# A change to a kernel

A Trainium2 kernel in raw Bass. Each change is traced through the code before it is run; then its result is given, and at the end why.

## The inputs

From the reference program:

~~~python
kernel_name = 'mk_gps_d1_gnn_r8_2e20fa'
~~~

The reference program's inputs, by name, type and shape:

~~~text
x: float32 [12500, 256]
src: int32 [212500]
dst: int32 [212500]
edge_weight: float32 [212500]
L0_gnn_W1: float32 [256, 256]
L0_gnn_b1: float32 [256]
L0_gnn_W2: float32 [256, 256]
L0_gnn_b2: float32 [256]
L0_gnn_eps: float32 [1]
L0_mix_w_qkv: float32 [768, 256, 5]
L0_mix_bn_gamma: float32 [768]
L0_mix_bn_beta: float32 [768]
L0_mix_w_dw: float32 [768, 1, 5]
L0_mix_w_pw: float32 [768, 32, 1]
L0_mix_w_res: float32 [256, 512, 1]
L0_mix_b_res: float32 [256]
L0_ffn_attention_mask: float32 [8, 1, 1, 512]
L0_ffn_wr: float32 [256, 1]
L0_ffn_br: float32 [1]
L0_ffn_w1: float32 [256, 1024]
L0_ffn_b1: float32 [1024]
L0_ffn_w2: float32 [1024, 256]
L0_ffn_b2: float32 [256]
~~~

## The kernel

This version passes the check below. Parts that the changes do not touch are left out, as marked.

~~~python
import itertools
from contextlib import ExitStack
import numpy as np
import concourse.bass as bass
from concourse import mybir
ALU = mybir.AluOpType
ACT = mybir.ActivationFunctionType
F32 = mybir.dt.float32
I32 = mybir.dt.int32
BF16 = mybir.dt.bfloat16
AX_X = mybir.AxisListType.X
P = 128
D = 256
C = 2
QC = 6
HID = 1024
HC = HID // P
RING = 18
SEL_RING = 22
LEAD = 12
EARLY_EDGES = 12
WINDOWS = 2
SLOTS = 35
BLOCKS = (0, 7, 10, 15, 19, 24, 27, 35)
QUARTERS = ((0, 10), (7, 19), (15, 27), (24, 35))
LEFT = ((0, 1, 2, 3, 4, 5, 6, 7, 8, 9), (15, 16, 17, 18, 19, 20, 21, 22, 23, 24, 25, 26))
RIGHT = ((10, 11, 12, 13, 14, 7, 8, 9, 15, 16, 17, 18), (27, 28, 29, 30, 31, 32, 33, 34, 24, 25, 26))
G = 7
LN_EPS = 1e-5
TINY = 1e-18
BALL = float(np.float32(1.0 - 1e-5))
AMAX = float(np.arctanh(np.float64(np.float32(1.0 - 1e-5))))
ATT_EPS = 1e-15
BIG = 1.0e6
LOWEST = -3.0e38
def products():
    order = []
    for h in range(2):
        for left, right in itertools.zip_longest(LEFT[h], RIGHT[h]):
            order += [(2 * h + side, k) for side, k in enumerate((left, right)) if k is not None]
    return order
PRODUCTS = products()
STEP_PRODUCTS = len(PRODUCTS)
GATHERS = list(dict.fromkeys(k for _, k in PRODUCTS))
PLACE = {k: n for n, k in enumerate(GATHERS)}
LAST_USE = {k: max(n for n, (_, kk) in enumerate(PRODUCTS) if kk == k) for k in GATHERS}
FIRST_OF = {q: min(n for n, (qq, _) in enumerate(PRODUCTS) if qq == q) for q in range(4)}
LAST_OF = {q: max(n for n, (qq, _) in enumerate(PRODUCTS) if qq == q) for q in range(4)}
FREED = [max(LAST_USE[k] for k in GATHERS[:n + 1]) for n in range(SLOTS)]
class Link:
    def __init__(self, eng, sem, per, i):
        self.eng, self.sem, self.per, self.n, self.i = eng, sem, per, 0, i
    def __call__(self, ins):
        self.n += 1
        ins.then_inc(self.sem, 1)
        self.eng.wait_ge(self.sem, self.i * self.per + self.n)
    def close(self):
        assert self.n == self.per, (self.n, self.per)
def build(nc, a, out):
    x, dst, edges = a["x"], a["dst"], a["edges"]
    N, E = x.shape[0], a["n_edges"]
    NT = -(-N // P)
    NS = NT // 2
    LAST = N - (NT - 1) * P
    ET = -(-E // P)
    EC = -(-ET // P)
    ROWS = EC * P * P
    assert E <= (SLOTS - 1) * P * NS and len(GATHERS) == SLOTS
    TOP = N // 2 - 1
    assert NT % (2 * G) == 0
    with ExitStack() as ctx:
        def sb(name, shape, dt=F32):
            return ctx.enter_context(nc.sbuf_tensor(name, shape, dt))
        def psum(name, shape, dt=F32):
            return ctx.enter_context(nc.psum_tensor(name, shape, dt))
        def sem(name):
            return ctx.enter_context(nc.semaphore(name))
        def dram(name, shape, dt=F32):
            return nc.dram_tensor(name, shape, dt, kind="Internal").ap()
        xn_dram = dram("xn_dram", (NT * P, D))
        tile_ends_dram = dram("tile_ends_dram", (EC, P))
        bounds_dram = dram("bounds_dram", (NT, 2), I32)
        unsorted_dram = dram("unsorted_dram", (P, 1))
        extra_first_dram = dram("extra_first_dram", (1, 2 * NS))
        resident = sb("resident", [P, C * NT * P])
        h0T = resident[:, :].rearrange("p (c n) -> p c n", c=C)
        window = [sb(f"window{b}", [P, SLOTS, 3], I32) for b in range(WINDOWS)]
        window_dst = [sb(f"window_dst{b}", [P, SLOTS]) for b in range(WINDOWS)]
        rings = sb("rings", [P, RING * D + SEL_RING * P // 2])
        msg = [rings[:, D * q:D * (q + 1)] for q in range(RING)]
        H = P // 2
        sel = [rings[:, RING * D + H * q:RING * D + H * (q + 1)] for q in range(SEL_RING)]
        rem_msg = sb("rem_msg", [P, D])
        rem_sel = sb("rem_sel", [P, P])
        rem_edges = sb("rem_edges", [P, 3], I32)
        rem_cols = sb("rem_cols", [P, 8])
        bounds = sb("bounds", [1, 2 * NT], I32)
        ident = sb("ident", [P, P])
        zeros = rem_sel[:, :]
        ones = rem_msg[:, 0:4]
        all_ones = msg[1][:, 0:P]
        iota = sb("iota", [P, 2 * P])
        weights = sb("weights", [P, 17 * D])
        ffn_weights = sb("ffn_weights", [P, 2 * C * HID])
        fb2_row = sb("fb2_row", [P, D])
        fb1 = sb("fb1", [P, HC])
        b2_row = sb("b2_row", [P, D])
        bres_row = sb("bres_row", [P, D])
        wr_row = sb("wr_row", [P, D])
        cols = sb("cols", [P, 64])
        b1_col, br_col, eps_col, eps1_col = cols[:, 0:2], cols[:, 2:3], cols[:, 3:4], cols[:, 4:5]
        gam, bet, wdw = cols[:, 8:14], cols[:, 14:20], cols[:, 20:26]
        bn_a, bn_b = cols[:, 26:32], cols[:, 32:38]
        att_eps_col, tiny_col = cols[:, 38:39], cols[:, 39:40]
        route_w = sb("route_w", [P, NT])
        work = sb("work", [P, 11120])
        def view(base, at, *shape):
            n = 1
            for s in shape:
                n *= s
            v = base[:, at:at + n]
            if len(shape) == 2:
                v = v.rearrange("p (a b) -> p a b", b=shape[1])
            if len(shape) == 3:
                v = v.rearrange("p (a b c) -> p a b c", b=shape[1], c=shape[2])
            return v
        wqkvT = view(weights, 0, C, QC * P)
        mixW = view(weights, 6 * D, QC, P)
# ... lines 129 to 136 left out
        agg_both = banks[3]
        agg = [agg_both[:, h * D:(h + 1) * D] for h in range(2)]
        params_landed = sem("params_landed")
        consts_ready = sem("consts_ready")
# ... lines 141 to 145 left out
        tmp_m = view(resident, C * NT * P - 4 * EC * P, EC * P)
        assert 6 * G * P <= NT * P - 4 * EC * P
        ends = view(msg[0], 0, EC)
        endsT = view(msg[1], 0, P)
        lohi = view(msg[2], 0, 8)
        lohi_i = view(msg[2], 16, 8).bitcast(I32)
        thr = view(msg[2], 32, 2)
        border = [msg[3 + k][:, 0:P] for k in range(2)]
        border_f = [msg[5 + k][:, 0:P] for k in range(2)]
        border_t = [msg[7 + k][:, 0:P] for k in range(2)]
        unsorted_col = msg[2][:, 40:41]
        unsorted_row = msg[0][0:1, 64:64 + P]
# ... lines 158 to 169 left out
        def tables_rows(pool):
            pool.dma_start(rows[:, :, :].bitcast(I32), dst[0:ROWS].rearrange("(c p j) -> p c j", p=P, j=P)
                           ).then_inc(rows_landed, 16)
            pool.dma_start(rows_next[:, :, :].bitcast(I32), dst[1:ROWS + 1].rearrange("(c p j) -> p c j", p=P, j=P)
                           ).then_inc(next_landed, 16)
        def tables_load(pool):
            pool.wait_ge(ends_out, 1)
            pool.dma_start(tile_ends_dram, endsT[:EC, :]).then_inc(ends_stored, 16)
            pool.wait_ge(ends_stored, 16)
            pool.dma_start(ends_bc[:NT], tile_ends_dram.rearrange("c j -> (c j)").partition_broadcast(NT)
                           ).then_inc(ends_landed, 16)
# ... lines 181 to 197 left out
            def load(dst_ap, src_ap):
                pool.dma_start(dst_ap, src_ap).then_inc(params_landed, 16)
# ... lines 200 to 239 left out
        N_CONST = 9
        def counted(eng, s, reg, by=1):
            eng.wait_ge(s, eng.snap(reg, min_val=1, max_val=1 << 20))
            eng.reg_add(reg, reg, by)
        def tables_vector(dve):
            v = nc.vector
            v.memset(att_eps_col, ATT_EPS)
            v.memset(tiny_col, TINY)
        def tables_ends(dve):
            v = nc.vector
            dve.wait_ge(rows_landed, 16)
            v.tensor_copy(rows, rows.bitcast(I32)).then_inc(rows_float, 1)
            dve.wait_ge(rows_float, 1)
            v.tensor_reduce(ends, rows, AX_X, ALU.max).then_inc(ends_ready, 1)
            dve.wait_ge(ends_turned, 1)
            v.tensor_copy(endsT[:EC, :], banks[0][0:EC, 0:P]).then_inc(ends_out, 1)
        def tables_order(dve):
            v = nc.vector
            dve.wait_ge(next_landed, 16)
            v.tensor_tensor(rows, rows, rows_next.bitcast(I32), ALU.is_gt).then_inc(order_compared, 1)
            dve.wait_ge(order_compared, 1)
            v.tensor_reduce(unsorted_col, rows.rearrange("p c j -> p (c j)"), AX_X, ALU.max).then_inc(order_ready, 1)
        def tables_chunks(dve):
            v = nc.vector
            link = Link(dve, bounds_link, 7, 0)
            dve.wait_ge(ends_landed, 16)
            dve.wait_ge(consts_ready, N_CONST)
            for z in range(2):
                link(v.tensor_scalar(tmp_m[:NT], ends_bc[:NT], thr[:NT, z:z + 1], BIG, ALU.is_lt, ALU.mult))
                link(v.tensor_tensor(tmp_m[:NT], tmp_m[:NT], iota_m[:NT], ALU.add))
                link(v.tensor_reduce(lohi[:NT, z:z + 1], tmp_m[:NT], AX_X, ALU.min))
            link(v.tensor_scalar(lohi[:NT, 0:2], lohi[:NT, 0:2], float(ET), None, ALU.min))
            v.tensor_copy(lohi_i[:NT, 0:2], lohi[:NT, 0:2]).then_inc(border_ready, 1)
            link.close()
# ... lines 274 to 296 left out
        EXTRA_LINKS = 35
        marks = view(work, 1792, 33 * NS)[0:1]
        def tables_extra(dve):
# ... lines 300 to 313 left out
            S = by_step[:, 0]
# ... lines 315 to 354 left out
        def tables_tensor(pe):
            pe.wait_ge(ends_ready, 1)
            nc.tensor.transpose(banks[0][0:EC, 0:P], ends, ident[:, :]).then_inc(ends_turned, 1)
        LN_EXP_SET, GELU_SET = 6, 11
        def load_act_set(act, number):
            act.add_instruction(mybir.InstLoadActFuncSet(name=nc.get_next_instruction_name(), act_func_set_id=number,
                                                         engine=mybir.EngineType.Activation, ins=[], outs=[]))
# ... lines 362 to 372 left out
        NG = NT // G
# ... lines 374 to 378 left out
        NORM_LINKS = 8
        var_ready, rsqrt_seed = sem("var_ready"), sem("rsqrt_seed")
        act_norm_link = sem("act_norm_link")
        def norm_cols(h):
            pair = [view(st[h], 56 + 16 * q, 2, 8)[:, :, 0:G] for q in range(3)]
            return pair + [st[h][:, 104 + 8 * q:104 + 8 * q + G] for q in range(4)]
        def newton(v, link, y, x_, t):
            link(v.tensor_tensor(t, y, y, ALU.mult))
            link(v.scalar_tensor_tensor(t, t, -0.5, x_, ALU.mult, ALU.mult))
            link(v.scalar_tensor_tensor(y, t, 1.5, y, ALU.add, ALU.mult))
        def node_rows(t, first, n):
            if isinstance(first, int):
                r = t[first * P:(first + n) * P, :]
            else:
                r = t[bass.ds(first * P, n * P), :]
            return r.rearrange("(t p) d -> p t d", p=P)
        def norm_sync(sp):
            def load(g):
                if g < NG - 1:
                    sp.dma_start(xb[g % 4], node_rows(x, g * G, G)).then_inc(x_landed[g % 4], 16)
                else:
                    sp.dma_start(xb[g % 4][:, 0:G - 1], node_rows(x, g * G, G - 1)).then_inc(x_landed[g % 4], 16)
                    sp.wait_ge(xlast_clear, 1)
                    sp.dma_start(xb[g % 4][0:LAST, G - 1], x[(NT - 1) * P:N, :]).then_inc(x_landed[g % 4], 16)
            def store(g):
                sp.dma_start(node_rows(xn_dram, g * G, G), xnb[g % 2]).then_inc(xn_stored[g % 2], 16)
# ... lines 405 to 473 left out
            def rsqrt_table(g):
                var, y, t = norm_cols(g % 2)[:3]
                link = Link(act, act_norm_link, 1, g)
                act.wait_ge(var_ready, g + 1)
                link(nc.scalar.activation(t, var, ACT.Ln))
                nc.scalar.activation(y, t, ACT.Exp, scale=-0.5).then_inc(rsqrt_seed, 1)
                link.close()
            def log(g):
                num, den, ln, s0 = norm_cols(g % 2)[3:]
                act.wait_ge(ln_in, g + 1)
                nc.scalar.activation(ln, num, ACT.Ln).then_inc(ln_out, 1)
            def scale(g, k):
                s0 = norm_cols(g % 2)[6]
                if k == 0:
                    act.wait_ge(s0_ready, g + 1)
                    if g >= 2:
                        act.wait_ge(gram_used, (g - 1) * G)
                nc.scalar.activation(hb[g % 2][:, k, 0:D], xnb[g % 2][:, k], ACT.Copy, scale=s0[:, k:k + 1]
                                     ).then_inc(h0_ready, 1)
            def copy(g, k):
                act.wait_ge(h0_turned, g * G + k + 1)
                t = g * G + k
                nc.scalar.activation(h0T[:, :, t * P:(t + 1) * P], turn_bank[k].rearrange("p (c n) -> p c n", c=C),
                                     ACT.Copy).then_inc(h0T_ready, 1)
# ... lines 498 to 539 left out
        def bn_scalar(act):
            link = Link(act, act_bn_link, 1, 0)
            act.wait_ge(bn_var_ready, 1)
            link(nc.scalar.activation(bn_t[:, 40:46], bn_t[:, 16:22], ACT.Ln))
            nc.scalar.activation(bn_y, bn_t[:, 40:46], ACT.Exp, scale=-0.5).then_inc(bn_seed, 1)
# ... lines 545 to 603 left out
        def bn_moments(pe):
            pe.wait_ge(gw_read, 1)
            for q in range(QC):
                for c in range(C):
                    ins = nc.tensor.matmul(banks[4][:, q:q + 1], gw[:, c, q * P:(q + 1) * P], ones[:, 0:1],
                                     start=(c == 0), stop=(c == C - 1))
            ins.then_inc(stat_done, 1)
# ... lines 611 to 633 left out
        sq_om = view(work, 9840, D).bitcast(BF16)
        sq_ft = [view(work, at_, P).bitcast(BF16) for at_ in (10096, 6144)]
        mix_s = [view(work, 8448 + 32 * h, 32) for h in range(2)]
        nsq = [m[:, 0:1] for m in mix_s]
# ... lines 638 to 650 left out
        sumk = [m[:, 16:32] for m in mix_s]
        slot_used = sem("slot_used")
        msg_landed = [sem(f"msg_landed{q}") for q in range(RING)]
        sel_ready = sem("sel_ready")
        window_landed = [sem(f"window_landed{b}") for b in range(WINDOWS)]
        dst_ready = sem("dst_ready")
        rem_used, rem_edges_landed, rem_dst_ready, rem_ready, rem_landed = (
# ... lines 658 to 670 left out
        xin_landed, xnin_landed = sem("xin_landed"), sem("xnin_landed")
        base_stored = sem("base_stored")
        x3_turned, x3T_ready, hid_done, hid_read = sem("x3_turned"), sem("x3T_ready"), sem("hid_done"), sem("hid_read")
        y_done, y_read = sem("y_done"), sem("y_read")
        mix_link, tail_link = sem("mix_link"), sem("tail_link")
        SUP_BANK, X3_BANK, W1_BANK, W2_BANK = banks[1], banks[2], banks[1], banks[2]
        H1_BANK, OUT_BANK, FT_BANK = (banks[0], banks[1], banks[0]), (banks[1], banks[2]), (banks[2], banks[1])
        HID_BANK, Y_BANK = [qkv_flat[:, q % 3] for q in range(4)], banks[0]
        FFN_AT, m_next = {}, 0
        for i in range(2, NS):
            if i % 9 != 8:
                FFN_AT[i], m_next = m_next, m_next + 1
        LATE = list(range(m_next, NS))
        ran = lambda i: sum(k <= i for k in FFN_AT)
        def x3_rows(m, h):
            return h0T[:, h, 2 * m * P:2 * (m + 1) * P]
        PE_AT = dict(w1=5, w2=11, qkv=18, outT=22, ft=26, h1=30, late=34, hid=38, y=41)
        DVE_AT = dict(scale=(6, 12), out=(8, 16), c=(15, 22), ft=(17, 36), sup=0, n4=1, f=5, y=6, x=4,
                      combine=(7, 15), rstd=20, tail_out=(25, 30), stage=30)
        def after(eng, s, v):
            if not (isinstance(v, int) and v <= 0):
                eng.wait_ge(s, v)
        def row_range(t, first, n):
            return t[bass.ds(first, n), :] if not isinstance(first, int) else t[first:first + n, :]
        def both_rows(t, i):
            return t[2 * i * P:2 * (i + 1) * P].rearrange("(t p) d -> p t d", p=P)
        def load_xn(eng, i):
            after(eng, sup_ready, i)
            eng.dma_start(xnin_both, both_rows(xn_dram, i)).then_inc(xnin_landed, 16)
        def load_x(eng, j):
            after(eng, w2_read, 2 * j)
            if j < NS - 1:
                eng.dma_start(xin_both, both_rows(x, j)).then_inc(xin_landed, 16)
            else:
                eng.dma_start(xin_both[:, 0], x[(NT - 2) * P:(NT - 1) * P]).then_inc(xin_landed, 16)
                eng.dma_start(xin_both[:LAST, 1], x[(NT - 1) * P:N]).then_inc(xin_landed, 16)
        def store_rows(eng, j):
            eng.wait_ge(out_ready, 2 * j + 2)
            if j < NS - 1:
                eng.dma_start(both_rows(out, j), x2_both).then_inc(base_stored, 16)
            else:
                eng.dma_start(out[(NT - 2) * P:(NT - 1) * P], x2_both[:, 0]).then_inc(base_stored, 16)
                eng.dma_start(out[(NT - 1) * P:N], x2_both[:LAST, 1]).then_inc(base_stored, 16)
        def load_window(eng, i):
            first = eng.value_load(bounds[0:1, 4 * i:4 * i + 1], min_val=0, max_val=ET * P)
            if i >= WINDOWS:
                eng.wait_ge(slot_used, RING + (i - WINDOWS + 1) * STEP_PRODUCTS)
            for k0, k1 in zip(BLOCKS, BLOCKS[1:]):
                eng.dma_start(window[i % WINDOWS][:, k0:k1, :].rearrange("p k c -> p (k c)"),
                              edges[bass.ds(first * 3 + 3 * P * k0, 3 * P * (k1 - k0))].rearrange("(p n) -> p n", p=P)
                              ).then_inc(window_landed[i % WINDOWS], 16)
        WINDOW_DONE = 16 * (len(BLOCKS) - 1)
        def main_sync(sp):
            sp.wait_ge(bounds_landed, 16)
            for i in range(WINDOWS):
                load_window(sp, i)
            sp.wait_ge(extra_ready, 1)
# ... lines 728 to 738 left out
        def main_pool(pool):
# ... lines 740 to 803 left out
            for i in range(NS):
                pool.wait_ge(window_landed[i % WINDOWS], WINDOW_DONE * (i // WINDOWS + 1))
                for n, k in enumerate(GATHERS):
                    G_ = i * SLOTS + n
                    if G_ >= RING:
                        back, m = divmod(G_ - RING, SLOTS)
                        pool.wait_ge(slot_used, RING + back * STEP_PRODUCTS + FREED[m] + 1)
                    else:
                        pool.wait_ge(slot_used, RING)
                    nc.gpsimd.indirect_dma_start(
                        out=msg[G_ % RING][:, :], out_offset=None, in_=xn_dram[:, :],
                        in_offset=bass.IndirectOffsetOnAxis(ap=window[i % WINDOWS][:, k, 0:1], axis=0)
                    ).then_inc(msg_landed[G_ % RING], 16)
                    if n == 0:
                        if i == 0:
# ... lines 819 to 823 left out
        def main_scalar(act):
            s = nc.scalar
            def mix_norms(i, h):
                act.wait_ge(s2_done, i * 2 + (h + 1))
                s.activation(sq_dump, qkv.rearrange("p r i s c -> p (r i s c)"),
                             ACT.Square, accum_out=nsq[h]).then_inc(nsq_ready, 1)
            def mix_s_seed(i, h, link):
                act.wait_ge(nsq_ready, i * 2 + (h + 1))
                link(s.activation(s_t[h], nsq[h], ACT.Ln, bias=tiny_col))
                s.activation(s_y[h], s_t[h], ACT.Exp, scale=-0.5).then_inc(s_seed, 1)
            def mix_v(i, h, link):
                act.wait_ge(s_ready, i * 2 + (h + 1))
                after(act, om_ready, i * 2 + h)
                q_in, k_in, v_in = (qkv[:, role].rearrange("p i s c -> p (i s c)") for role in range(3))
                link(s.activation(om, v_in, ACT.Square, scale=s_col[h], bias=att_eps_col))
                link(s.activation(om, om, ACT.Ln))
                s.activation(ratio, om, ACT.Exp, scale=-1.0)
                s.activation(vs, v_in, ACT.Identity, scale=s_col[h], bias=att_eps_col).then_inc(vs_ready, 1)
                s.activation(v_raw, v_in, ACT.Copy)
                s.activation(rk, k_in, ACT.Relu)
                s.activation(rq, q_in, ACT.Relu).then_inc(v_read, 1)
            def mix_n3(i, h, link):
                act.wait_ge(om_ready, i * 2 + (h + 1))
                link(s.activation(sq_om, om, ACT.Square, accum_out=n3sq[h]))
                link(s.activation(n3_t[h], n3sq[h], ACT.Ln, bias=tiny_col))
                s.activation(n3_y[h], n3_t[h], ACT.Exp, scale=-0.5).then_inc(n3_ready, 1)
            def mix_outT(i, h):
                act.wait_ge(om_turned, i * 2 + (h + 1))
                after(act, ft_done, i * 2 + h)
                s.activation(outT.rearrange("p c n -> p (c n)"), OUT_BANK[h][:, :], ACT.Copy
                             ).then_inc(outT_ready, 1)
            def mix_n4(i, h):
                act.wait_ge(ft_read, i * 2 + (h + 1))
                return s.activation(sq_ft[h], ft[h], ACT.Square, accum_out=n4sq[:, h:h + 1])
            def mix_n4_seed(i, link):
                after(act, w2_done, i)
                link(mix_n4(i, 1))
                link(s.activation(n4_t, n4sq, ACT.Ln, bias=tiny_col))
                s.activation(n4_y, n4_t, ACT.Exp, scale=-0.5).then_inc(n4_ready, 1)
            def mix_exp(i):
                act.wait_ge(n4c_ready, i + 1)
                s.activation(e4, n4, ACT.Exp, scale=-2.0).then_inc(th_ready, 1)
            def tail_var_seed(j, link):
                act.wait_ge(var2_ready, j + 1)
                link(s.activation(tail_t, tail_var, ACT.Ln))
                s.activation(tail_y, tail_t, ACT.Exp, scale=-0.5).then_inc(var2_seed, 1)
            def tail_supT(j):
                act.wait_ge(sup_turned, j + 1)
                after(act, w2_done, j)
                s.activation(supT.rearrange("p c n -> p (c n)"), SUP_BANK[:, :], ACT.Copy).then_inc(supT_ready, 1)
            def tail_g1(j):
                act.wait_ge(w1_done, j + 1)
                for c in range(C):
                    ins = s.activation(gT[:, c], W1_BANK[:, c * D:(c + 1) * D], ACT.Relu, bias=b1_col[:, c:c + 1])
                ins.then_inc(g1_ready, 1)
            def ffn_x3T(m):
                act.wait_ge(x3_turned, m + 1)
                after(act, hid_done, 4 * m)
                s.activation(x3T.rearrange("p c n -> p (c n)"), X3_BANK[:, :], ACT.Copy).then_inc(x3T_ready, 1)
            def ffn_gelu(m, q):
                act.wait_ge(hid_done, 4 * m + (q + 1))
                after(act, y_done, m)
                for e in range(2):
                    k = 2 * q + e
                    ins = s.activation(hT[:, k], HID_BANK[q][:, e * D:(e + 1) * D], ACT.Gelu_apprx_tanh,
                                       bias=fb1[:, k:k + 1])
                ins.then_inc(hid_read, 1)
            def ffn(m):
                for q in range(4):
                    ffn_gelu(m, q)
            def mix_h2(i, q):
                after(act, s2_done, i * 2)
                act.wait_ge(h1_done, i * 3 + (q + 1))
                for e in range(2):
                    k = 2 * q + e
                    ins = s.activation(h2T[:, k], H1_BANK[q][:, e * D:(e + 1) * D], ACT.Relu,
                                       scale=bn_a[:, k:k + 1], bias=bn_b[:, k:k + 1])
                ins.then_inc(h2_ready, 1)
            def step(i, j, m):
# ... lines 903 to 920 left out
                mix_v(i, 1, mix)
                if not last:
                    mix_h2(i + 1, 0)
                if j >= 0:
                    tail_var_seed(j, tail)
                    tail.close()
                mix_n4(i, 0)
                if not last:
                    mix_h2(i + 1, 1)
                    mix_h2(i + 1, 2)
                mix_outT(i, 1)
                mix_n3(i, 1, mix)
                mix.close()
                if m is not None:
                    load_act_set(act, GELU_SET)
                    ffn(m)
# ... lines 937 to 959 left out
                    ffn_x3T(m + 1)
        MIX_LINKS, TAIL_LINKS = 24, 19
        def y_rows(m):
            return h0T[:, :, 2 * m * P:2 * (m + 1) * P]
        def ffn_result(m):
            nc.vector.wait_ge(y_done, m + 1)
            nc.vector.tensor_tensor(y_rows(m), Y_BANK[:, :].rearrange("p (t d) -> p t d", d=D),
                                    fb2_row[:, :].unsqueeze(1).broadcast_to([P, 2, D]), ALU.add).then_inc(y_read, 1)
        def main_vector(dve):
            v = nc.vector
            def start_step(i):
                b = i % WINDOWS
                if i >= WINDOWS:
                    dve.wait_ge(slot_used, RING + (i - WINDOWS + 1) * STEP_PRODUCTS)
                dve.wait_ge(window_landed[b], WINDOW_DONE * (i // WINDOWS + 1))
                v.tensor_scalar(window_dst[b][:, :], window[b][:, :, 1], float(-2 * P * i), None, ALU.add
                                ).then_inc(dst_ready, 1)
            def edge(i, n):
                b, at_ = i % WINDOWS, i * STEP_PRODUCTS + n
                q, k = PRODUCTS[n]
                dve.wait_ge(slot_used, RING + max(0, at_ - SEL_RING + 1))
                if n == 0:
                    dve.wait_ge(dst_ready, i + 1)
                v.tensor_scalar(sel[at_ % SEL_RING], iota[:, q * H:(q + 1) * H], window_dst[b][:, k:k + 1],
                                window[b][:, k, 2:3].bitcast(F32), ALU.is_equal, ALU.mult).then_inc(sel_ready, 1)
            def mix_scale(i, h, link):
                dve.wait_ge(s_seed, i * 2 + (h + 1))
                newton(v, link, s_y[h], nsq[h], s_t[h])
                v.tensor_scalar(s_col[h], s_y[h], AMAX, 1.0, ALU.mult, ALU.min).then_inc(s_ready, 1)
            def mix_recip(i, h, link):
                dve.wait_ge(vs_ready, i * 2 + (h + 1))
                link(v.tensor_tensor(ratio, ratio, vs, ALU.mult))
                v.tensor_tensor(vs, vs, ratio, ALU.mult)
            def mix_ratio(i, h, link):
                dve.wait_ge(v_read, i * 2 + (h + 1))
                link(v.scalar_tensor_tensor(ratio, v_raw, s_col[h], ratio, ALU.mult, ALU.mult))
                link(v.scalar_tensor_tensor(ratio, vs, 2.0, ratio, ALU.subtract, ALU.mult))
            def mix_om(i, h, link):
                v.tensor_reduce(sumk[h], rk.rearrange("p (g d) -> p g d", d=32), AX_X, ALU.add)
                link(v.scalar_tensor_tensor(ratio, rq, -1.0, ratio, ALU.mult, ALU.mult))
                v.tensor_tensor(om.rearrange("p (g d) -> p g d", d=32), ratio.rearrange("p (g d) -> p g d", d=32),
                                sumk[h].unsqueeze(2).broadcast_to([P, 16, 32]), ALU.mult).then_inc(om_ready, 1)
            def mix_c(i, h, link):
                dve.wait_ge(n3_ready, i * 2 + (h + 1))
                newton(v, link, n3_y[h], n3sq[h], n3_t[h])
                link(v.tensor_tensor(n3_t[h], s_col[h], s_col[h], ALU.mult))
                link(v.scalar_tensor_tensor(c_col[h], n3_y[h], AMAX, n3_t[h], ALU.mult, ALU.min))
            def mix_ft(i, h):
                dve.wait_ge(ft_done, i * 2 + (h + 1))
                v.scalar_tensor_tensor(ft[h], FT_BANK[h][:, 0:D], c_col[h], bres_row[:, :],
                                       ALU.mult, ALU.add).then_inc(ft_read, 1)
            def mix_n4(i, link):
                dve.wait_ge(n4_ready, i + 1)
                newton(v, link, n4_y, n4sq, n4_t)
                v.tensor_tensor(n4, n4sq, n4_y, ALU.mult).then_inc(n4c_ready, 1)
            def mix_f(i, link):
                dve.wait_ge(th_ready, i + 1)
                link(v.tensor_scalar(n4_t, e4, 1.0, None, ALU.add))
                v.tensor_scalar(e4, e4, -1.0, 1.0, ALU.mult, ALU.add)
                link(v.reciprocal(n4_t, n4_t))
                link(v.tensor_tensor(e4, e4, n4_t, ALU.mult))
                link(v.scalar_tensor_tensor(f4, e4, BALL, n4_y, ALU.min, ALU.mult))
            def take_sup(i):
                dve.wait_ge(slot_used, RING + (i + 1) * STEP_PRODUCTS)
                dve.wait_ge(xnin_landed, i * 16 + 16)
                after(dve, sup_turned, i)
                v.scalar_tensor_tensor(sup_both, xnin_both.rearrange("p a b -> p (a b)"), eps1_col, agg_both[:, :],
                                       ALU.mult, ALU.add).then_inc(sup_ready, 1)
            def add_b2(j, link):
                dve.wait_ge(xin_landed, j * 16 + 16 + (16 if j == NS - 1 else 0))
                link(v.tensor_tensor(xin_both, xin_both, b2_row[:, :].unsqueeze(1).broadcast_to([P, 2, D]), ALU.add))
            def combine(j, h, link):
                dve.wait_ge(w2_done, j + 1)
                after(dve, base_stored, j * 16)
                v.tensor_tensor(u_row, xin[h], W2_BANK[:, h * D:(h + 1) * D], ALU.add).then_inc(w2_read, 1)
                dve.wait_ge(w2_read, j * 2 + (h + 1))
                link(v.scalar_tensor_tensor(x2b[h], ft[h], f_col[h], u_row, ALU.mult, ALU.add))
                v.bn_stats(tail_stats[h], x2b[h]).then_inc(stats_ready, 1)
                dve.wait_ge(stats_ready, NG + 2 * j + h + 1)
                link(v.bn_aggr(tail_mv[:, h], tail_stats[h]))
            def tail_variance(j):
                v.tensor_scalar(tail_var, tail_mv[:, :, 1], LN_EPS, None, ALU.add).then_inc(var2_ready, 1)
            def tail_rstd(j, link):
                dve.wait_ge(var2_seed, j + 1)
                newton(v, link, tail_y, tail_var, tail_t)
            def tail_out(j, h, link):
                x3 = x3_rows(j, h)
                link(v.tensor_scalar(x3, x2b[h], tail_mv[:, h, 0:1], tail_y[:, h:h + 1], ALU.subtract, ALU.mult))
                v.tensor_tensor_reduce(u_row, x3, wr_row[:, :], 1.0, 0.0, ALU.mult, ALU.add, tail_acc[:, h:h + 1])
                link(v.tensor_tensor(x2b[h], x2b[h], x3, ALU.add))
                v.tensor_scalar(route_w[:, j * 2 + h:j * 2 + h + 1], tail_acc[:, h:h + 1], br_col, None, ALU.add
                                ).then_inc(out_ready, 1)
            def step(i, j, mm):
                mix = Link(dve, mix_link, MIX_LINKS, i)
                tail = Link(dve, tail_link, TAIL_LINKS, j)
                last = i == NS - 1
                for k in range(STEP_PRODUCTS):
                    if k == DVE_AT["stage"] and not last:
                        start_step(i + 1)
                    ahead = k + LEAD
                    nxt = ahead >= STEP_PRODUCTS
                    if not (last and nxt) and not (i == 0 and ahead < EARLY_EDGES):
                        edge(i + nxt, ahead % STEP_PRODUCTS)
                    if j >= 0:
                        if k == DVE_AT["sup"]:
                            take_sup(j)
                        if k == DVE_AT["n4"]:
                            mix_n4(j, tail)
                        if k == DVE_AT["y"] and mm is not None:
                            ffn_result(mm)
                        if k == DVE_AT["f"]:
                            mix_f(j, tail)
                        if k == DVE_AT["x"]:
                            add_b2(j, tail)
                        for h in range(2):
                            if k == DVE_AT["combine"][h]:
                                combine(j, h, tail)
                                if h == 1:
                                    tail_variance(j)
                        if k == DVE_AT["rstd"]:
                            tail_rstd(j, tail)
                        for h in range(2):
                            if k == DVE_AT["tail_out"][h]:
                                tail_out(j, h, tail)
                    for h in range(2):
                        if k == DVE_AT["scale"][h]:
# ... lines 1086 to 1097 left out
                if j >= 0:
                    tail.close()
            def early(first, n):
                if first == 0:
                    dve.wait_ge(bounds_landed, 16)
                    start_step(0)
                for k in range(first, n):
                    edge(0, k)
            bn_vector(dve, early)
            for i in range(NS):
# ... lines 1108 to 1114 left out
            add_b2(j, tail)
            combine(j, 0, tail)
            combine(j, 1, tail)
            tail_variance(j)
            tail_rstd(j, tail)
            tail_out(j, 0, tail)
            tail_out(j, 1, tail)
            tail.close()
            ffn_result(LATE[0])
        def main_tensor(pe):
            te = nc.tensor
            rem = pe.alloc_register("rem_t")
            pe.reg_mov(rem, 1)
            def remainder(i, h):
                def body():
                    r = pe.snap(rem, min_val=1, max_val=1 << 20)
                    pe.wait_ge(rem_ready, r)
                    pe.wait_ge(rem_landed, r * 16)
                    te.matmul(agg[h], rem_sel[:, :], rem_msg[:, :], start=False, stop=False,
                              skip_group_check=True).then_inc(rem_used, 1)
                    pe.reg_add(rem, rem, 1)
                if i == 0:
                    pe.wait_ge(extra_ready, 1)
                t = i * 2 + h
                more = pe.value_load(extra_count[0:1, t:t + 1], min_val=0, max_val=ET)
                with pe.If(more > 0):
                    with pe.Fori(0, more):
                        body()
            def edge(i, n):
                q, k = PRODUCTS[n]
                h, side = q // 2, q % 2
                first = h == 0 and n == FIRST_OF[q]
                gathered = i * SLOTS + PLACE[k]
                if n == 0:
                    after(pe, sup_ready, i)
                if n == STEP_PRODUCTS - 1:
                    remainder(i, 0)
                    remainder(i, 1)
                pe.wait_ge(sel_ready, i * STEP_PRODUCTS + n + 1)
                pe.wait_ge(msg_landed[gathered % RING], 16 * (gathered // RING + 1))
                te.matmul(agg[h][side * H:(side + 1) * H], sel[(i * STEP_PRODUCTS + n) % SEL_RING], msg[gathered % RING],
                          start=first, stop=n == STEP_PRODUCTS - 1, skip_group_check=True).then_inc(slot_used, 1)
            def mix_h1(i, q):
                if q == 0:
                    after(pe, y_read, ran(i - 2))
                elif q == 1:
                    after(pe, outT_ready, i * 2 - 1)
                else:
                    pe.wait_ge(h2_ready, i * 3 + 1)
                for e in range(2):
                    k = 2 * q + e
                    for c in range(C):
                        ins = te.matmul(H1_BANK[q][:, e * D:(e + 1) * D], wqkvT[:, c, k * P:(k + 1) * P],
                                        h0T[:, c, 2 * i * P:2 * (i + 1) * P], start=(c == 0), stop=(c == C - 1))
                ins.then_inc(h1_done, 1)
            def mix_qkv(i, h):
                pe.wait_ge(h2_ready, i * 3 + 3)
                after(pe, v_read, i * 2 + h)
                for k in range(QC):
                    lhs = h2T[:, k, h * P:(h + 1) * P]
                    te.transpose(qkv[:, k // 2, k % 2, 0, :], lhs, ident[:, :])
                    ins = te.matmul(qkv[:, k // 2, k % 2, 1, :], lhs, mixW[:, k, :], start=True, stop=True)
                ins.then_inc(s2_done, 1)
            def mix_outT(i, j, h):
                pe.wait_ge(om_ready, i * 2 + (h + 1))
                if h == 0:
                    after(pe, g1_ready, j + 1)
                else:
                    pe.wait_ge(ft_read, i * 2 + 1)
                for c in range(4):
                    ins = te.transpose(OUT_BANK[h][:, c * P:(c + 1) * P], om[:, c * P:(c + 1) * P], ident[:, :])
                ins.then_inc(om_turned, 1)
            def mix_ft(i, j, h):
                pe.wait_ge(outT_ready, i * 2 + (h + 1))
                if h == 0:
                    after(pe, w2_read, j * 2 + 2)
                elif i < NS - 1:
                    pe.wait_ge(h2_ready, i * 3 + 5)
                for c in range(4):
                    ins = te.matmul(FT_BANK[h][:, 0:D], outT[:, c], wresT[:, c], start=(c == 0), stop=(c == 3))
                ins.then_inc(ft_done, 1)
            def tail_supT(j):
                pe.wait_ge(sup_ready, j + 1)
                pe.wait_ge(ft_read, j * 2 + 2)
                for h in range(2):
                    for c in range(C):
                        ins = te.transpose(SUP_BANK[:, (2 * c + h) * P:(2 * c + h + 1) * P], sup[h][:, c * P:(c + 1) * P],
                                           ident[:, :])
                ins.then_inc(sup_turned, 1)
            def tail_w1(j):
                pe.wait_ge(supT_ready, j + 1)
                for o in range(C):
                    for c in range(C):
                        ins = te.matmul(W1_BANK[:, o * D:(o + 1) * D], w1T[:, c, o * P:(o + 1) * P], supT[:, c],
                                        start=(c == 0), stop=(c == C - 1))
                ins.then_inc(w1_done, 1)
            def tail_w2(j, turned):
                pe.wait_ge(g1_ready, j + 1)
                after(pe, x3T_ready, turned)
                for h in range(2):
                    for c in range(C):
                        ins = te.matmul(W2_BANK[:, h * D:(h + 1) * D], gT[:, c, h * P:(h + 1) * P], w2T[:, c],
                                        start=(c == 0), stop=(c == C - 1))
                ins.then_inc(w2_done, 1)
            def ffn_turn(m, i):
                pe.wait_ge(out_ready, 2 * m + 2)
                pe.wait_ge(outT_ready, 2 * i)
                if m > LATE[0]:
                    pe.wait_ge(w2_read, 2 * NS)
                    pe.wait_ge(x3T_ready, m)
                for h in range(2):
                    for c in range(C):
                        ins = te.transpose(X3_BANK[:, (2 * c + h) * P:(2 * c + h + 1) * P],
                                           x3_rows(m, h)[:, c * P:(c + 1) * P], ident[:, :])
                ins.then_inc(x3_turned, 1)
            def ffn_hidden(m, q, i):
                if q == 0:
                    pe.wait_ge(x3T_ready, m + 1)
                    pe.wait_ge(v_read, 2 * min(i + 1, NS))
                    after(pe, hid_read, m * 4)
                elif q == 3:
# ... lines 1236 to 1242 left out
            def ffn_project(m, q, i):
                pe.wait_ge(hid_read, m * 4 + (q + 1))
                if q == 0:
                    pe.wait_ge(h2_ready, 3 * min(i + 2, NS))
                    after(pe, y_read, m)
                for e in range(2):
                    k = 2 * q + e
                    for h in range(2):
                        ins = te.matmul(Y_BANK[:, h * D:(h + 1) * D], hT[:, k, h * P:(h + 1) * P], fw2[:, k],
                                        start=(k == 0 and h == 0), stop=(k == HC - 1), skip_group_check=True)
                if q == 3:
                    ins.then_inc(y_done, 1)
            def step(i, j, m):
                done = EARLY_EDGES if i == 0 else 0
                def edges_to(n):
                    nonlocal done
                    while done < n:
                        edge(i, done)
                        done += 1
# ... lines 1262 to 1304 left out
            pe.wait_ge(h0T_ready, NT)
            te.matmul(agg[0][:, 0:1], ident[:, :], ident[:, 0:1], start=True, stop=True).then_inc(slot_used, RING)
            bn_products(pe)
            bn_moments(pe)
# ... lines 1309 to 1312 left out
            pe.wait_ge(bn_ready, 1)
            te.matmul(banks[4][:, 0:1], ident[:, :], ident[:, 0:1], start=True, stop=True).then_inc(rem_used, 1)
            mix_h1(0, 2)
            for i in range(NS):
# ... lines 1317 to 1323 left out
            def choice(m):
                nonlocal counted_rounds
                if m > LATE[0] and counted_rounds < len(ROUND_TRIES):
                    pe.wait_ge(cnt_ready, counted_rounds + 1)
                    n = ROUND_TRIES[counted_rounds]
                    te.matmul(banks[3][:, 0:n], all_ones, cnts[:, 0:n], start=True, stop=True).then_inc(tot_done, 1)
                    counted_rounds += 1
                elif m > LATE[0] and counted_rounds == len(ROUND_TRIES):
# ... lines 1332 to 1334 left out
                    te.matmul(banks[4][:, 0:NT], below, eq, start=True, stop=True)
                    te.matmul(banks[4][:, P:P + NT], all_ones, eq, start=True, stop=True).then_inc(prefix_done, 1)
                    counted_rounds += 1
            for m in LATE:
# ... lines 1339 to 1354 left out
        BITS, WIDE = 31, 3
        ROUNDS = (BITS - 1) // WIDE
        TRIES = 2 ** WIDE - 1
        steps = [1 << (BITS - 1)] + [k << (BITS - 1 - WIDE * (n + 1)) for n in range(ROUNDS) for k in range(1, TRIES + 1)]
        assert ROUNDS * WIDE == BITS - 1
        ROUND_TRIES = [1, 1] + [TRIES] * ROUNDS
        VISITS = 4
        at = lambda n, w: work[:, n:n + w]
# ... lines 1363 to 1377 left out
        def only_nodes(pool, dst_ap, src_ap):
            return nc.gpsimd.affine_select(out=dst_ap, in_=src_ap, compare_op=ALU.is_ge, fill=LOWEST, base=N - 1,
                                           pattern=[[-P, NT]], channel_multiplier=-1)
        def route_pool(pool):
            pool.wait_ge(slot_used, RING + NS * STEP_PRODUCTS)
            nc.gpsimd.memset(all_ones, 1.0).then_inc(route_consts, 1)
            pool.wait_ge(route_consts, 1)
# ... lines 1385 to 1393 left out
        def ranks(v, link, counts):
            link(v.tensor_copy(pre, counts[:, 0:NT]))
            link(v.tensor_tensor_scan(incl, all_ones[:, 0:NT], counts[:, P:P + NT], 0.0, ALU.mult, ALU.add))
            link(v.tensor_tensor(pre, pre, incl, ALU.add))
            link(v.tensor_tensor(pre, pre, counts[:, P:P + NT], ALU.subtract))
        def route_vector(dve):
# ... lines 1400 to 1412 left out
            dve.wait_ge(vv_ready, 1)
            def search(turn, first, n):
                step = Link(dve, bit_link, 5, turn)
                values, low = bits[:, first:first + n], bits_f[:, first:first + 1]
# ... lines 1417 to 1442 left out
        CH = 7
        NCH = NT // CH
# ... lines 1445 to 1447 left out
        HOMES = len(flat)
# ... lines 1449 to 1452 left out
        def home(c):
            return flat[c % HOMES]
        def moved(c):
            return 16 * (c // HOMES + 1 + (c == NCH - 1))
        def last_sync(sp):
            def parts(c):
                if c < NCH - 1:
                    return [(out[c * CH * P:(c + 1) * CH * P].rearrange("(t p) d -> p t d", p=P), home(c))]
                first = c * CH * P
                return [(out[first:first + (CH - 1) * P].rearrange("(t p) d -> p t d", p=P), home(c)[:, 0:CH - 1]),
                        (out[first + (CH - 1) * P:N], home(c)[:LAST, CH - 1])]
            def load(c):
                for rows_, buf in parts(c):
                    sp.dma_start(buf, rows_).then_inc(row_landed[c % HOMES], 16)
            def store(c):
                sp.wait_ge(row_ready, c + 1)
                for rows_, buf in parts(c):
                    sp.dma_start(rows_, buf).then_inc(row_stored[c % HOMES], 16)
# ... lines 1471 to 1501 left out
        def _(sp):
            norm_sync(sp)
            main_sync(sp)
            last_sync(sp)
        @block.gpsimd
        def _(pool):
            tables_rows(pool)
            tables_pool(pool)
            tables_load(pool)
            tables_bounds(pool)
            params_pool(pool)
            main_pool(pool)
            route_pool(pool)
        @block.scalar
        def _(act):
            norm_scalar(act)
            bn_scalar(act)
            main_scalar(act)
        @block.vector
        def _(dve):
            tables_vector(dve)
            norm_vector(dve)
            main_vector(dve)
            route_vector(dve)
            last_vector(dve)
        @block.tensor
        def _(pe):
            norm_tensor(pe)
            main_tensor(pe)
def kernel(**inputs):
    import concourse.bacc as bacc
    from concourse.bass_utils import run_bass_kernel_spmd
    A = {k: np.ascontiguousarray(v) for k, v in inputs.items()}
# ... lines 1535 to 1542 left out
    def roles(w, axis):
        s = w.shape
        w = w.reshape(s[:axis] + (8, 3, 32) + s[axis + 1:])
        return np.swapaxes(w, axis, axis + 1).reshape(s)
# ... lines 1547 to 1565 left out
    for name, arr in laid.items():
        arr = np.ascontiguousarray(arr)
        arrays["in_" + name] = arr
        args[name] = nc.dram_tensor("in_" + name, arr.shape, mybir.dt.from_np(arr.dtype), kind="ExternalInput").ap()
    args["n_edges"] = n_edges
    out = nc.dram_tensor("out", A["x"].shape, F32, kind="ExternalOutput").ap()
# ... lines 1572 to 1575 left out
~~~

## The check

Each version is built for the chip and then run in the instruction-level simulator with its race detector on. The run must end, and the outputs must be finite and agree with the reference within bounds. A version can fail by a data race, a semaphore race, a deadlock, NaN or inf, wrong values, a read of memory that it has not written, or a refusal by the build. The simulator fills memory that was never written with NaN and refuses most reads of bytes that still belong to an earlier tile. The race detector takes semaphore waits and drains, with what follows from them, as order. Queue order serves between TensorE's matmuls and transposes, except in the row-tile case below; on another engine it does not order a compute instruction's write after an earlier compute instruction's read, whatever the distance. It also counts as data races, when nothing orders them, two engines on one PSUM bank and 32-partition quadrant, reads included; two matmuls from different row tiles of one tiling mode into one bank and quadrant; and two Pool instructions in which different Q7 cores both read or both write the same 16 partitions, the cores being counted from each operand's start partition. A wait on an engine's compute instruction covers its earlier compute instructions. Most reads of SBUF or PSUM bytes last written under another tensor's name are refused, padding included.

## Change 1, to the kernel above

~~~diff
--- before.py
+++ after.py
@@ -15,9 +15,9 @@
 QC = 6
 HID = 1024
 HC = HID // P
-RING = 18
-SEL_RING = 22
-LEAD = 12
+RING = 16
+SEL_UNITS = 30
+LEAD = 20
 EARLY_EDGES = 12
 WINDOWS = 2
 SLOTS = 35
@@ -37,16 +37,30 @@
     order = []
     for h in range(2):
         for left, right in itertools.zip_longest(LEFT[h], RIGHT[h]):
-            order += [(2 * h + side, k) for side, k in enumerate((left, right)) if k is not None]
+            order += [(2 * h + side, k) for side, k in ((1, right), (0, left)) if k is not None]
     return order
 PRODUCTS = products()
 STEP_PRODUCTS = len(PRODUCTS)
 GATHERS = list(dict.fromkeys(k for _, k in PRODUCTS))
 PLACE = {k: n for n, k in enumerate(GATHERS)}
 LAST_USE = {k: max(n for n, (_, kk) in enumerate(PRODUCTS) if kk == k) for k in GATHERS}
+FIRST_USE = {k: min(n for n, (_, kk) in enumerate(PRODUCTS) if kk == k) for k in GATHERS}
+REACHES = {k: sorted(q for q, kk in PRODUCTS if kk == k) for k in GATHERS}
 FIRST_OF = {q: min(n for n, (qq, _) in enumerate(PRODUCTS) if qq == q) for q in range(4)}
 LAST_OF = {q: max(n for n, (qq, _) in enumerate(PRODUCTS) if qq == q) for q in range(4)}
 FREED = [max(LAST_USE[k] for k in GATHERS[:n + 1]) for n in range(SLOTS)]
+def one_hot_places(steps):
+    place, freed, holds, at = {}, {}, [-1] * SEL_UNITS, 0
+    for i in range(steps):
+        for k in GATHERS:
+            n = len(REACHES[k])
+            units = range(at % SEL_UNITS, at % SEL_UNITS + n)
+            assert units.stop <= SEL_UNITS
+            place[i, k], freed[i, k] = units.start, max(holds[u] for u in units) + 1
+            for u in units:
+                holds[u] = i * STEP_PRODUCTS + LAST_USE[k]
+            at += n
+    return place, freed
 class Link:
     def __init__(self, eng, sem, per, i):
         self.eng, self.sem, self.per, self.n, self.i = eng, sem, per, 0, i
@@ -86,10 +100,13 @@
         h0T = resident[:, :].rearrange("p (c n) -> p c n", c=C)
         window = [sb(f"window{b}", [P, SLOTS, 3], I32) for b in range(WINDOWS)]
         window_dst = [sb(f"window_dst{b}", [P, SLOTS]) for b in range(WINDOWS)]
-        rings = sb("rings", [P, RING * D + SEL_RING * P // 2])
+        rings = sb("rings", [P, RING * D + SEL_UNITS * P // 2])
         msg = [rings[:, D * q:D * (q + 1)] for q in range(RING)]
         H = P // 2
-        sel = [rings[:, RING * D + H * q:RING * D + H * (q + 1)] for q in range(SEL_RING)]
+        SEL_AT, SEL_FREED = one_hot_places(NS)
+        def one_hot(i, k, first, n):
+            at = RING * D + (SEL_AT[i, k] + first) * H
+            return rings[:, at:at + n * H]
         rem_msg = sb("rem_msg", [P, D])
         rem_sel = sb("rem_sel", [P, P])
         rem_edges = sb("rem_edges", [P, 3], I32)
@@ -975,13 +992,16 @@
                 v.tensor_scalar(window_dst[b][:, :], window[b][:, :, 1], float(-2 * P * i), None, ALU.add
                                 ).then_inc(dst_ready, 1)
             def edge(i, n):
-                b, at_ = i % WINDOWS, i * STEP_PRODUCTS + n
-                q, k = PRODUCTS[n]
-                dve.wait_ge(slot_used, RING + max(0, at_ - SEL_RING + 1))
+                b, k = i % WINDOWS, PRODUCTS[n][1]
+                if FIRST_USE[k] < n:
+                    return
+                quarters = REACHES[k]
+                dve.wait_ge(slot_used, RING + SEL_FREED[i, k])
                 if n == 0:
                     dve.wait_ge(dst_ready, i + 1)
-                v.tensor_scalar(sel[at_ % SEL_RING], iota[:, q * H:(q + 1) * H], window_dst[b][:, k:k + 1],
-                                window[b][:, k, 2:3].bitcast(F32), ALU.is_equal, ALU.mult).then_inc(sel_ready, 1)
+                v.tensor_scalar(one_hot(i, k, 0, len(quarters)), iota[:, quarters[0] * H:(quarters[-1] + 1) * H],
+                                window_dst[b][:, k:k + 1], window[b][:, k, 2:3].bitcast(F32),
+                                ALU.is_equal, ALU.mult).then_inc(sel_ready, 1)
             def mix_scale(i, h, link):
                 dve.wait_ge(s_seed, i * 2 + (h + 1))
                 newton(v, link, s_y[h], nsq[h], s_t[h])
@@ -1053,12 +1073,15 @@
                 mix = Link(dve, mix_link, MIX_LINKS, i)
                 tail = Link(dve, tail_link, TAIL_LINKS, j)
                 last = i == NS - 1
+                if i == 0:
+                    for n in range(EARLY_EDGES, LEAD):
+                        edge(0, n)
                 for k in range(STEP_PRODUCTS):
                     if k == DVE_AT["stage"] and not last:
                         start_step(i + 1)
                     ahead = k + LEAD
                     nxt = ahead >= STEP_PRODUCTS
-                    if not (last and nxt) and not (i == 0 and ahead < EARLY_EDGES):
+                    if not (last and nxt):
                         edge(i + nxt, ahead % STEP_PRODUCTS)
                     if j >= 0:
                         if k == DVE_AT["sup"]:
@@ -1150,9 +1173,9 @@
                 if n == STEP_PRODUCTS - 1:
                     remainder(i, 0)
                     remainder(i, 1)
-                pe.wait_ge(sel_ready, i * STEP_PRODUCTS + n + 1)
+                pe.wait_ge(sel_ready, gathered + 1)
                 pe.wait_ge(msg_landed[gathered % RING], 16 * (gathered // RING + 1))
-                te.matmul(agg[h][side * H:(side + 1) * H], sel[(i * STEP_PRODUCTS + n) % SEL_RING], msg[gathered % RING],
+                te.matmul(agg[h][side * H:(side + 1) * H], one_hot(i, k, REACHES[k].index(q), 1), msg[gathered % RING],
                           start=first, stop=n == STEP_PRODUCTS - 1, skip_group_check=True).then_inc(slot_used, 1)
             def mix_h1(i, q):
                 if q == 0:
~~~

### Trace

1. The diff, hunk by hunk.
- Constants: `RING` goes from 18 to 16, `SEL_RING` 22 is replaced by `SEL_UNITS` 30, and `LEAD` goes from 12 to 20. `DVE_AT` and `PE_AT` are not in the diff.
- `products()` puts the right side first. `FIRST_USE`, `REACHES` and `one_hot_places` are new.
- The width of `rings` is now written with `SEL_UNITS`, and `sel` gives way to `one_hot(i, k, first, n)`.
- The Vector `edge` builds one one-hot per gather, one or two units wide. It waits on `slot_used` at `SEL_FREED` and increments `sel_ready` once per gather.
- The Vector `step` emits edges 12 to 19 up front at i = 0 and drops the `EARLY_EDGES` skip.
- The PE `edge` waits for `sel_ready` at `gathered + 1` and reads `one_hot`.

2. Product order. h = 0 gives n0 (1,10), n1 (0,0), n2 (1,11), ..., n10 (1,7), n15 (0,7), n16 (1,15), n20 (1,17), n21 (1,18). h = 1 gives n22 (3,27), n23 (2,15), ..., n41 (2,24), n42 (3,26), n43 (2,25), n44 (2,26). `STEP_PRODUCTS` is 45, and 35 gathers are distinct, matching `SLOTS`. The build assert on `len(GATHERS)` holds.

3. Does the swap damage accumulation? `FIRST_OF[1]` = 0 starts partitions 64 to 127 of bank 3, and `FIRST_OF[0]` = 1 starts partitions 0 to 63. By the Trainium skill's page "PSUM — Partial Sum Buffer", a start clears bits over the bank in the quadrants it writes. The two starts touch different quadrants, and the h = 1 products then overwrite cleared columns 256 to 511 first. The result is sound.

4. Space: the old width was 18·256 + 22·64 = 6016 words, and the new one is 16·256 + 30·64 = 6016. No growth.

5. Units. Ten gathers (7, 8, 9, 15 to 18, 24, 25, 26) take two units, so a step takes 20 + 25 = 45 units. Does a pair straddle the ring end?
- On even steps the pairs start at 10, 13, 16, 18, 20, 22, 24, 8, 11, 13.
- On odd steps (offset 15) they start at 25, 28, 1, 3, 5, 7, 9, 23, 26, 28.
- The greatest stop is 30, so `assert units.stop <= SEL_UNITS` holds. The quarters of a pair are adjacent, so the `iota` slice is 128 wide and fits the output.

6. `sel_ready` count: step i adds 35, in order of first use. PE waits for `i * SLOTS + PLACE[k] + 1`. For the second use of 7 (n15) that is place 10, count 11, already met. The index `REACHES[k].index(q)` picks the right half: for k = 7, q = 0 gives the first unit and q = 1 the second.

7. Message ring at 16: gather p waits for `FREED[p-16] + 1` products. Place 26 (k = 20, first used at n33) waits for FREED[10] = 15. Place 31 (k = 24, n38) waits for FREED[15] = 23. Place 34 (n42) waits for FREED[18] = 29. In the next step, place 15 (n16) waits for FREED[34] = 44 of the step before. Each is met before PE needs the gather.

8. One-hot reuse: can the new `slot_used` waits on Vector block work that PE needs?
- At loop trip k, edge k + 20 is built. Trip 0 (n20, units 22 and 23) needs units 7 and 8 of the ring, whose last holder ended with n41 of the step before, so 42 products.
- Trip 19 (n39) reuses a unit of gather 7 and needs 16 products of the present step.
- At trip 22 the need is 18. The waits trail k by three or more, against nine before.
- PE at 18 (`qkv`) needs Vector trip 6, and at 26 (`ft`) it needs `w2_read` from trip 15, where at most 6 products are demanded. No cycle is visible here. PE's own `step` body is left out, so exact placements stay open.

9. The lead across the step boundary. In the Vector `step`:
`if k == DVE_AT["stage"] and not last: start_step(i + 1)`, with `stage=30`, then `ahead = k + LEAD`, `nxt = ahead >= STEP_PRODUCTS`, and `edge(i + nxt, ahead % STEP_PRODUCTS)`.
- With the old lead of 12, `ahead` reached 45 at k = 33. `start_step(i + 1)` had been issued at k = 30, three trips earlier.
- With the lead of 20, `ahead` is 45 at k = 25. The call is then `edge(i + 1, 0)` while `start_step(i + 1)` is still five trips away.

10. What does that edge do at i = 0, k = 25? The call is `edge(1, 0)`, where k is `PRODUCTS[0][1]` = 10 and `FIRST_USE[10]` = 0, so the early return is not taken. `slot_used` is awaited at 16 + 14 (n13 of step 0 releases ring unit 15), which PE can reach with the one-hots already built. Then `if n == 0: dve.wait_ge(dst_ready, i + 1)` waits for 2.

11. Who raises `dst_ready`? The printed increment is the `tensor_scalar` in `start_step`, on Vector. `early` calls `start_step(0)`, giving 1. The second increment is in `start_step(1)` at k = 30 on the same queue, behind the blocked wait. The remainder path has its own `rem_dst_ready`. The Trainium skill ("Trainium Architecture — The Big Picture") gives each engine its own instruction stream and program counter, so Vector cannot pass its own wait. The value stays 1.

12. Does step 0 of the loop always reach this? `assert NT % (2 * G) == 0` makes NT at least 14 and NS at least 7, so step 0 is not `last`. The up-front edges 12 to 19 and trips 0 to 24 (edges 20 to 44) need only window 0, already staged. PE then completes step 0's products at most and needs Vector's `take_sup(0)`, which is behind the wait. Every engine comes to rest.

13. Other places: the last step skips next-step edges under `not (last and nxt)`. Left-out users of `rings` in the norm, routing and final phases (`flat`, `norm_vector`, `last_vector`) cannot be judged. Had the wait passed, the edge would have read `window_dst[1]` before its write, but the wait comes first.

14. Forecast: the unit ring, the counts and the message ring hold. The lead of 20 puts the next step's first edge at trip 25 while its staging stays at trip 30, so Vector waits for its own later increment of `dst_ready`. This is certain on every schedule and is met in the first main step. The run should hang.

Verdict before the run: it deadlocks (chance of passing: 2 in 100).

### Result

The version deadlocked.

~~~text
DeadlockException: Deadlock detected!
simulate(): machine quiescent with 29 timeline(s) still parked — deadlock:
  core 0 I-17754: parked on SemWait { wait: SyncWait { sync_type: semaphore, id: 194, ant_name: Some("ft_read"), wait_mode: sem_ge_imm, wait_value: Some(2), wait_reg: None }, receive_overhead_ns: 8 }
  core 0 I-190: parked on SemWait { wait: SyncWait { sync_type: semaphore, id: 203, ant_name: Some("sup_ready"), wait_mode: sem_ge_imm, wait_value: Some(1), wait_reg: None }, receive_overhead_ns: 0 }
  core 0 I-23884: parked on SemWait { wait: SyncWait { sync_type: semaphore, id: 175, ant_name: Some("dst_ready"), wait_mode: sem_ge_imm, wait_value: Some(2), wait_reg: None }, receive_overhead_ns: 7 }
[cut]
~~~

## Trying a fix

Steps 9 to 11 found it: I-23884 parks on `dst_ready` for 2, the wait of `edge(1, 0)` at trip 25. Staging must come no later than trip `STEP_PRODUCTS - LEAD`; moving `stage` there keeps the lead of 20. The message is cut after three parked timelines.

~~~diff
--- before.py
+++ after.py
@@ -704,5 +704,5 @@
         PE_AT = dict(w1=5, w2=11, qkv=18, outT=22, ft=26, h1=30, late=34, hid=38, y=41)
         DVE_AT = dict(scale=(6, 12), out=(8, 16), c=(15, 22), ft=(17, 36), sup=0, n4=1, f=5, y=6, x=4,
-                      combine=(7, 15), rstd=20, tail_out=(25, 30), stage=30)
+                      combine=(7, 15), rstd=20, tail_out=(25, 30), stage=STEP_PRODUCTS - LEAD)
         def after(eng, s, v):
             if not (isinstance(v, int) and v <= 0):
~~~

Within trip 25 `start_step(i + 1)` stands before `edge(i + 1, 0)`, so the count of 2 can arrive. Its `slot_used` wait asks only for the products through step i - 1, which `take_sup` already demanded at trip 0, and no space grows. The earlier wait on `window_landed` brings a small risk from the left-out part of `main_sync`. Left-out users of `rings` could hide a second fault; a pass is likelier. Chance of passing: 82 in 100.

The patched version passed the check.

The run confirms that staging at trip 25, ahead of `edge(i + 1, 0)`, ends the hang, and bears out the unit ring, the counts and the message ring on the simulator. The patched version was not run on a chip. The patch cures the fault and keeps the lead of 20; it gives up only the five trips by which `start_step(i + 1)` and its wait for the window used to come later. The worries over `main_sync` and the other users of `rings` rested on left-out lines, and no fault showed there.

## Why change 1 failed

The deciding rule comes from the code and the message: an in-order stream cannot pass its own wait. The Trainium skill's architecture page gives each engine one instruction stream and program counter, so a chip would hang too (not run). Before the change, with a lead of 12, the crossing at k = 33 lay behind the staging, and that order protected these lines.

The trace in hindsight. Steps 9 to 11 decided it. One slip: step 8 says "n20, units 22 and 23) needs units 7 and 8". Gather 17 takes units 22 and 23 on even steps and 7 and 8 on odd ones, and waits on those same units; from step 1 on the count is 42 products of the step before either way. The parked `sup_ready` wait for 1, whose engine the message does not name, agrees with step 12. The early read of `window_dst[1]` that step 13 names is absent from the patched version, where staging comes first in the same trip. Step 8's doubt about the left-out PE `step` body is settled for the simulator by the patched version, which keeps the unit ring and the lead.

To carry over. When a look-ahead distance across a step boundary grows, recompute the trip at which the first next-step item is issued and compare it with the trip that stages that step's data on the same queue; a wait placed on a queue ahead of the only increment that can satisfy it hangs.
